# A change to a kernel

A Trainium2 kernel in raw Bass. Each change is traced through the code before it is run; then its result is given, and at the end why.

## The inputs

From the reference program:

~~~python
kernel_name = 'mk_adaln_d1_jaxref_r8_b07b06'
~~~

The reference program's inputs, by name, type and shape:

~~~text
L0_attn_x: float32 [4, 1024, 128]
L0_attn_A_log: float32 [128, 16]
L0_attn_B_param: float32 [128, 16]
L0_attn_C_param: float32 [128, 16]
L0_attn_log_dt: float32 [128]
L0_attn_in_w: float32 [256, 128]
L0_attn_in_b: float32 [256]
L0_attn_out_w: float32 [128, 128]
L0_attn_out_b: float32 [128]
L0_attn_ln_g: float32 [128]
L0_attn_ln_b: float32 [128]
L0_ffn_W_proj: float32 [128, 128]
L0_ffn_b_proj: float32 [128]
L0_ffn_W_gate: float32 [128, 8]
L0_ffn_W1: float32 [8, 128, 512]
L0_ffn_b1: float32 [8, 512]
L0_ffn_ln1_g: float32 [8, 512]
L0_ffn_ln1_b: float32 [8, 512]
L0_ffn_W2: float32 [8, 512, 128]
L0_ffn_b2: float32 [8, 128]
L0_ffn_ln_g: float32 [128]
L0_ffn_ln_b: float32 [128]
L0_c: float32 [4, 128]
L0_wmod: float32 [128, 768]
~~~

## The kernel

This version passes the check below. Parts that the changes do not touch are left out, as marked.

~~~python
import concourse.bass as bass
from concourse import mybir
from contextlib import ExitStack
FP32 = mybir.dt.float32
BF16 = mybir.dt.bfloat16
I32 = mybir.dt.int32
ALU = mybir.AluOpType
ACT = mybir.ActivationFunctionType
AX = mybir.AxisListType
P = 128
B, L, D = 4, 1024, 128
NS = 16
IC = L // P
NT = B * IC
HT = IC // 2
N = B * L
E, H = 8, 512
# ... lines 18 to 20 left out
QD = 32
JQ = P // QD
LN_EPS = 1e-5
LOG_LO = -18.420680743952367
PJ = D + E
# ... lines 26 to 37 left out
class Steps:
    def __init__(self, eng, sem):
        self.eng, self.sem, self.base, self.n = eng, sem, 0, 0
    def mark(self, ins):
        ins.then_inc(self.sem, 1)
        self.n += 1
        return self.now()
    def now(self):
        return self.base + self.n
    def settle(self, upto=None):
        self.eng.wait_ge(self.sem, self.now() if upto is None else upto)
# ... lines 49 to 54 left out
def adaln_program(nc, x, A_log, B_param, C_param, log_dt, in_w, in_b, out_w, out_b, ln_g, ln_b,
                  W_proj, b_proj, W_gate, W1, b1, ln1_g, ln1_b, W2, b2, f_ln_g, f_ln_b, c, wmod, out):
    k_pad = nc.dram_tensor("k_pad", [D, 2 * P], FP32, kind="Internal").ap()
    la_rows = nc.dram_tensor("la_rows", [D, NS], FP32, kind="Internal").ap()
    rows = nc.dram_tensor("rows", [N, 3 * D], FP32, kind="Internal").ap()
    out_rows = out.rearrange("b l d -> (b l) d")
    ctx = ExitStack()
    with ctx:
        def sb(name, shape, dt=FP32):
            return ctx.enter_context(nc.sbuf_tensor(name, shape, dt))
        def sem(name):
            return ctx.enter_context(nc.semaphore(name))
        X = sb("X", [P, B, IC, D])
# ... lines 68 to 70 left out
        BIG = sb("BIG", [P, TRING * 4 * JQ * P])
# ... lines 72 to 78 left out
        KN = BIG[:, 0:NS * P].rearrange("p (n l) -> p n l", n=NS)
        NR = sb("NR", [P, IC, D])
        NTt = sb("NTt", [P, IC, P])
        YT2 = V[:, 0:IC, :]
# ... lines 83 to 95 stand in the diff
        AL = sb("AL", [P, NS])
        BP = sb("BP", [P, NS])
# ... lines 98 to 101 left out
        LA32 = sb("LA32", [P, QD])
        CB32 = sb("CB32", [P, QD])
        LAT = sb("LAT", [P, QD])
        CBT = sb("CBT", [P, QD])
        AQ = sb("AQ", [P, QD])
        KP = sb("KP", [P, 2 * P])
        iota_d = sb("iota_d", [P, P])
        iota_d1 = sb("iota_d1", [P, P])
# ... lines 110 to 120 stand in the diff
        lngc = sb("lngc", [P, 1])
        lnbc = sb("lnbc", [P, 1])
# ... lines 123 to 132 stand in the diff
        part_in = sb("part_in", [3, 2 * D], BF16)
        part_out = sb("part_out", [3, D], BF16)
        part_pb = sb("part_pb", [3, B * PJ], BF16)
        below = sb("below", [3, 2])
# ... lines 137 to 201 left out
        st1 = sb("st1", [P, RING, 2, 6])
        mv1 = sb("mv1", [P, RING, 2, 2])
# ... lines 204 to 225 stand in the diff
        s_lb = sem("log_decay_broadcast")
        s_wst = sem("state_input_weights_ready")
        s_vl = sem("state_output_exponents_ready")
        s_v = sem("state_output_weights_ready")
        s_aq = sem("chunk_decay_ready")
        s_sbz = sem("block_states_zeroed")
# ... lines 232 to 241 stand in the diff
        s_r2e = sem("projection_weights_ready")
        s_gl = sem("final_gates_ready")
# ... lines 244 to 246 left out
        s_vx = sem("input_variances_ready")
        s_rx = sem("input_rstds_ready")
        s_vh = sem("modulated_variances_ready")
        s_rh = sem("modulated_rstds_ready")
        s_nb = sem("norm_shifts_ready")
# ... lines 252 to 297 left out
        s_x1 = sem("x1_ready")
        s_nl = sem("last_x1_rows_normed")
# ... lines 300 to 305 stand in the diff
            at = 2 if q in SPARE_BANK_UNITS else 6
            return PS[:, at:at + 2, :]
        def bc(ap, shape):
            return ap.to_broadcast(shape)
        def row_onehots(c):
            return nc.vector.tensor_tensor(OR[:, OHC * c:OHC * c + OHC], bc(iota_b[:].unsqueeze(1), [P, OHC, P]),
                                     bc(rowb[:, OHC * c:OHC * c + OHC].unsqueeze(2), [P, OHC, P]), ALU.is_equal)
        block = ctx.enter_context(nc.Block())
        @block.sync
        def _(sp):
            with nc.allow_non_contiguous_dma("small vectors"):
                for dst, src in ((AL[:], A_log), (LD[:], log_dt.rearrange("(d a) -> d a", a=1))):
                    sp.dma_start(dst, src).then_inc(s_ssm, 16)
# ... lines 319 to 334 stand in the diff
            sp.dma_start(Wst[:, 0:D * NS],
                         bass.AP(tensor=la_rows.tensor, offset=0, ap=[[0, P], [1, D * NS]])).then_inc(s_lb, 16)
            sp.wait_ge(s_kp, 1)
            sp.dma_start(k_pad, KP[:]).then_inc(s_kd, 16)
            for dst, src in ((gb1[:, 0, :], ln1_g.rearrange("e (k p) -> (e k) p", p=P)),
                             (gb1[:, 1, :], ln1_b.rearrange("e (k p) -> (e k) p", p=P)),
                             (b1n[:], b1.rearrange("e (k p) -> (e k) p", p=P)), (b2n[:], b2)):
                sp.dma_start(dst, src).then_inc(s_e, 16)
            for m, src in enumerate((f_ln_g, f_ln_b)):
                sp.dma_start(lngb[:, m, :], bass.AP(tensor=src.tensor, offset=0, ap=[[0, P], [1, D]])
                             ).then_inc(s_bc, 16)
            def toeplitz(k):
                for j in range(JQ):
                    src = bass.AP(tensor=k_pad.tensor, offset=(QD * j + 4 * k) * 2 * P,
                                  ap=[[1, P], [2 * P, 4], [1, P]])
                    sp.dma_start(T[:, SLOT[k], :, j, :], src).then_inc(s_t[k], 16)
            sp.wait_ge(s_kd, 16)
            for k in INSIDE[:TRING]:
                toeplitz(k)
            for k in range(TRING, 8):
                sp.wait_ge(s_in, k - TRING + 1)
                toeplitz(k)
            sp.wait_ge(s_y, 8)
            sp.dma_start(W1s, W1.rearrange("e d h -> d e h")).then_inc(s_w12, 16)
            sp.dma_start(W2s, W2.rearrange("e (k q) d -> q e k d", q=P)).then_inc(s_w12, 16)
            sp.wait_ge(s_b3, 2)
            for q in range(3):
                sp.dma_start(BR1[q:q + 1].rearrange("p e h -> p (e h)"), b1p[:, q, :]).then_inc(s_br, 16)
                sp.dma_start(BR2[q:q + 1].rearrange("p e d -> p (e d)"), b2p[:, q, :]).then_inc(s_br, 16)
            sp.wait_ge(s_gl, 1)
            for b in range(B):
                sp.dma_start(rows[b * L:(b + 1) * L, 2 * D:3 * D].rearrange("(i p) d -> p i d", p=P),
                             bc(GL[:, b:b + 1, :], [P, IC, D])).then_inc(s_xf, 16)
            for b in range(B):
                for h in range(2):
                    q, i = 2 * b + h, HT * h
                    at = b * L + i * P
                    sp.wait_ge(s_x1b, q + 1)
# ... lines 373 to 376 left out
                sp.wait_ge(s_pje, 2 * b + 2)
                sp.dma_start(rows[b * L:(b + 1) * L, 0:D].rearrange("(i p) d -> p i d", p=P),
                             XF[:, b * IC:(b + 1) * IC, :]).then_inc(s_xf, 16)
            sp.wait_ge(s_pre, 16 * 2 * B)
            for u in range(RING):
                sp.wait_ge(s_sc[u], 16 * (MAX_TILES // RING))
        @block.gpsimd
        def _(pool):
# ... lines 385 to 389 left out
            step.mark(g.memset(ident[:], 0.0))
# ... lines 391 to 393 left out
            count_up(part[:], 1, 0, 0, 1)
            count_up(left[:], 1, P - 1, 0, -1).then_inc(s_iota, 1)
            step.settle()
            g.affine_select(out=ident[:], in_=ident[:], pattern=[[-1, P]], compare_op=ALU.not_equal, fill=1.0,
# ... lines 398 to 403 stand in the diff
            pool.wait_ge(s_la, 2)
            def v_exponents(c):
                n = QD // 4
                g.tensor_tensor(V[:, c * n:c * n + n, :], bc(iota_d1[:].unsqueeze(1), [P, n, P]),
                                bc(LAT[:, c * n:c * n + n].unsqueeze(2), [P, n, P]), ALU.mult).then_inc(s_vl, 1)
            def rstd(w, h, ready, done, count):
                pool.wait_ge(ready, count)
                g.tensor_tensor(rs[:, w, h, :], ve[:, w, h, :], half[:, 0:HT], ALU.pow).then_inc(done, 1)
# ... lines 412 to 449 stand in the diff
            count_up(tiota_b[:], NT, 0, 1, 0)
            count_up(erev[:], E, E, -1, 0)
# ... lines 452 to 459 left out
            g.affine_select(out=lower[:], in_=onesb[:], pattern=[[1, P]], compare_op=ALU.is_gt, fill=0.0,
                            base=0, channel_multiplier=-1).then_inc(s_one, 1)
            pool.wait_ge(s_gl, 1)
            for q in range(2 * B):
# ... lines 464 to 468 left out
                g.tensor_tensor(Hh[:, u, i:i + HT], X[:, u, i:i + HT], bc(GLB[:, u:u + 1, :], [P, HT, D]),
                                ALU.add).then_inc(s_x1b, 1)
            for n, half_t in enumerate(HALVES):
                pool.wait_ge(s_ot, n + 1)
                g.tensor_tensor(OT[:, half_t, 1, :], OT[:, half_t, 0, :],
                                bc(tiota_b[:, half_t].unsqueeze(2), [P, NT // 2, MAX_TILES]),
                                ALU.mult).then_inc(s_ott, 1)
# ... lines 476 to 503 left out
        def _(act):
            a = nc.scalar
            with nc.allow_non_contiguous_dma("c transposed"):
# ... lines 507 to 537 stand in the diff
                q = 2 * b + h
                act.wait_ge(s_nb, before + q + 1)
                if clear:
                    act.wait_ge(turned, q - 1)
                for i in range(HT):
                    last = a.activation(NR[:, HT * h + i, :], tiles(src, b, h)[:, i, :], ACT.Identity,
                                        bias=nb[:, h, i:i + 1], scale=rs[:, 1, h, i:i + 1])
                last.then_inc(s_n, 1)
            def turned(b, h):
                act.wait_ge(s_tp, 2 * b + h + 1)
                a.copy(NTt[:, HT * h:HT * h + HT, :], PS[:, h, :]).then_inc(s_nt, 1)
            def split_uz(b, h):
                act.wait_ge(s_uz, 2 * b + h + 1)
                src = PS[:, 2 + 2 * h:4 + 2 * h, :].rearrange("p k (a c) -> p (k a) c", a=2)
# ... lines 552 to 558 stand in the diff
            split_uz(0, 0)
# ... lines 560 to 568 left out
            act.wait_ge(s_ptr, 2)
            a.copy(gb1T[:].rearrange("p m e k -> p (m e k)"), PS[:, 2, 0:2 * QD]).then_inc(s_etr, 1)
            act.wait_ge(s_vl, 4)
            a.activation(V[:], V[:], ACT.Exp).then_inc(s_v, 1)
# ... lines 573 to 580 left out
            for k in range(8):
# ... lines 582 to 584 left out
                dst = YS[:, k % 2, :, P - 1:P]
                dst = bass.AP(tensor=dst.tensor, offset=dst.offset, ap=[*dst.ap[:-1], [-1, P]])
                a.copy(dst, PS[:, k, :].rearrange("p (g q) -> p g q", g=4)).then_inc(s_ys, 1)
                if k == 1:
                    block_states(1)
            def gated(q):
# ... lines 591 to 594 left out
                a.copy(YT2[:, HT * h:HT * h + HT, :], PS[:, h, :]).then_inc(s_nt2, 1)
            def projected(q):
                act.wait_ge(s_pj, q + 1)
                src = proj_banks(q).rearrange("p k (a c) -> p (k a) c", a=2)
                a.copy(XF[:, HT * q:HT * q + HT, :], src[:, :, 0:D])
                a.copy(LG[:, HT * q:HT * q + HT, :], src[:, :, D:PJ]).then_inc(s_pje, 1)
# ... lines 601 to 618 left out
            for n, half_t in enumerate(HALVES):
                act.wait_ge(s_ot, n + 1)
                a.activation(OT[:, half_t, 2, :], OT[:, half_t, 0, :], ACT.Identity,
                             scale=part[:, 0:1]).then_inc(s_otp, 1)
            def copy_xt(t, u, first):
# ... lines 624 to 626 left out
                a.copy(XT[:, u, :], PS[:, 4, 0:P]).then_inc(s_xt, 1)
            def gelu(t, u, first):
# ... lines 629 to 632 left out
                for k in range(KC):
                    a.activation(AT[:, u, k, :], PS[:, 3, P * k:P * k + P], ACT.Gelu,
                                 bias=gb1T[:, 1, bass.ds(e, 1), k],
                                 scale=gb1T[:, 0, bass.ds(e, 1), k]).then_inc(s_a, 1)
# ... lines 637 to 649 left out
        def _(dve):
            v = nc.vector
            step = Steps(dve, s_dve)
            v.memset(LA32[:], 0.0)
            v.memset(CB32[:], 0.0)
            step.mark(v.memset(KP[:, P:2 * P], 0.0))
# ... lines 656 to 658 left out
            step.settle()
# ... lines 660 to 674 stand in the diff
                c = 4 * w + 2 * h
                v.memset(tick[:, c:c + 1], 0.0)
                for i in range(HT):
                    last = v.bn_stats(st[:, w, h, i, :], src[:, i, :])
                return last
            def row_means(w, h):
                c = 4 * w + 2 * h + 1
                v.memset(tick[:, c:c + 1], 0.0)
                for i in range(HT):
                    last = v.bn_aggr(mv[:, w, h, i, :], st[:, w, h, i, :])
                return last
            def row_vars(w, h):
                return v.tensor_scalar(ve[:, w, h, :], mv[:, w, h, :, 1], LN_EPS, None, ALU.add)
            def shifts(h):
                return v.scalar_tensor_tensor(nb[:, h, :], mv[:, 1, h, :, 0], -1.0, rs[:, 1, h, :],
# ... lines 690 to 715 stand in the diff
                    ins = v.scalar_tensor_tensor(dst[:, i, :], dst[:, i, :], rs[:, 0, h, i:i + 1], sa,
                                                 ALU.mult, ALU.add)
                shifted = step.mark(ins)
# ... lines 719 to 727 stand in the diff
                for m in range(2):
                    step.mark(v.tensor_copy(tmp, row))
                    step.settle()
                    step.mark(v.scalar_tensor_tensor(row, tmp, below[:, m:m + 1], row, ALU.mult, ALU.add))
                    step.settle()
# ... lines 733 to 754 stand in the diff
                modulate(b, 0)
# ... lines 756 to 758 left out
            step.mark(row_means(1, 1))
            step.settle()
# ... lines 761 to 788 stand in the diff
                step.settle()
# ... lines 790 to 803 left out
            three_parts(row_pb[:], part_pb[:], part_pb[:]).then_inc(s_r2e, 1)
            step.mark(v.memset(St[:, 0], 0.0))
            dve.wait_ge(s_aq, 1)
            for c2 in range(2):
# ... lines 808 to 819 left out
                v.tensor_tensor(S, S, bc(CBT[:, half_g].unsqueeze(2).unsqueeze(3), [P, 16, IC, B]),
                                ALU.mult).then_inc(s_st, 1)
# ... lines 822 to 827 left out
            for k in range(8):
                dve.wait_ge(s_yt, k + 1)
                zk = Z[:].rearrange("p i b (j g) -> p g j (i b)", g=QD)[:, 4 * k:4 * k + 4]
                src = PS[:, k, :].rearrange("p (g j m) -> p g j m", g=4, j=JQ)
                for g4 in range(4):
                    last = v.tensor_tensor(zk[:, g4], src[:, g4], zk[:, g4], ALU.mult)
                last.then_inc(s_yz, 1)
            def mixer_step(q, shift_earlier=True):
                b, h = q // 2, q % 2
                dve.wait_ge(s_op, q + 1)
                xb, hb = X[:, b, HT * h:HT * h + HT, :], Hh[:, b, HT * h:HT * h + HT, :]
                ps = PS[:, 2 + h, :].rearrange("p (i d) -> p i d", d=D)
                step.mark(v.tensor_tensor(ps, ps, hb, ALU.add))
# ... lines 841 to 847 stand in the diff
                step.settle()
                v.tensor_tensor(xb, ps, xb, ALU.add).then_inc(s_x1, 1)
# ... lines 850 to 852 left out
                step.mark(row_means(1, h))
                step.settle()
                row_vars(1, h).then_inc(s_vh, 1)
            def normed_here(q):
                h = q % 2
                dve.wait_ge(s_rh, 2 * B + q + 1)
# ... lines 859 to 973 left out
            def expert_step(t, k, rounds=None):
# ... lines 975 to 988 left out
                if not static or 1 <= t <= MAX_TILES:
# ... lines 990 to 992 left out
                    v.tensor_scalar(NH[:, w, :], PS[:, w, :], mv1[:, w, 0, 0:1], rs1[:, w, 0:1],
                                    ALU.subtract, ALU.mult).then_inc(s_nh, 1)
                token = XG[:, (k - RING - 1) % XRING]
                if final:
                    if rounds is not None:
                        dve.wait_ge(s_sc[w], 16 * rounds)
                    v.scalar_tensor_tensor(FO[:, w, :], PS[:, 5 + w, 0:D], mv1[:, w, 1, 0:1], token[:, 2 * D:3 * D],
                                           ALU.subtract, ALU.mult).then_inc(s_fo, 1)
# ... lines 1001 to 1006 left out
                if final:
                    dve.wait_ge(s_rsd1, t)
                    dve.wait_ge(s_fo, t - RING)
                    v.scalar_tensor_tensor(FO[:, w, :], FO[:, w, :], rs1[:, w, 1:2], token[:, D:2 * D],
                                           ALU.mult, ALU.add).then_inc(s_f, 1)
                if stats:
                    step.settle()
                    v.tensor_scalar(ve1[:, u, pairs], mv1[:, u, pairs, 1], LN_EPS, None, ALU.add).then_inc(s_var1, 1)
# ... lines 1015 to 1029 left out
        def _(pe):
            m = nc.tensor
            def fill(bank, rows, n):
# ... lines 1033 to 1069 stand in the diff
                pe.wait_ge(s_nt, q + 1)
                for i in range(HT):
                    dst = PS[:, 2 + 2 * h + i // 2, i % 2 * 256:i % 2 * 256 + 256]
# ... lines 1073 to 1083 stand in the diff
            with nc.tensor.Fori(1, B) as b:
                for h in range(2):
# ... lines 1086 to 1089 left out
            for b in range(B):
                last = m.matmul(pb_product(b), bc(cbsT[:, 0, b:b + 1], [P, 3]), WPG[:], start=True, stop=True)
            last.then_inc(s_r2, 1)
            pe.wait_ge(s_uze, 2 * B - 1)
            m.transpose(PS[:, 2, 0:QD], gb1[:, 0, :], ident[0:QD, 0:QD])
            m.transpose(PS[:, 2, QD:2 * QD], gb1[:, 1, :], ident[0:QD, 0:QD]).then_inc(s_ptr, 1)
            def inside(k):
                pe.wait_ge(s_t[k], 16 * JQ)
                for g in range(4 * k, 4 * k + 4):
                    for j in range(JQ):
                        last = m.matmul(PS[QD * j:QD * j + QD, k, g % 4 * P:g % 4 * P + P], Um[:, :, QD * j + g],
                                 T[:, SLOT[k], g % 4, j, :], start=(g % 4 == 0), stop=False, skip_group_check=True)
# ... lines 1102 to 1108 stand in the diff
                    d = QD * j + g
                    last = m.matmul(PS[QD * j:QD * j + QD, 6 + g // 16, g % 16 * QD:g % 16 * QD + QD],
                                    Wst[:, d * NS:d * NS + QD], Um[:, :, d], start=True, stop=True,
                                    skip_group_check=True)
# ... lines 1113 to 1127 left out
            for k in INSIDE[2:TRING]:
                if k == 2:
                    pe.wait_ge(s_etr, 2)
# ... lines 1131 to 1141 left out
            def gated_turn(q):
                for i in range(HT):
                    last = m.transpose(PS[:, q % 2, P * i:P * i + P], Z[:, HT * (q % 2) + i, q // 2, :], ident[:])
                last.then_inc(s_tp2, 1)
            def gated_out(q):
                h = q % 2
# ... lines 1148 to 1154 stand in the diff
                for i in range(HT):
                    last = m.matmul(PS[:, 2 + h, P * i:P * i + P], YT2[:, HT * h + i, :], outwT[:],
                                    start=False, stop=True, skip_group_check=True)
# ... lines 1158 to 1166 left out
            def project(q):
# ... lines 1168 to 1173 left out
                for k in range(2):
                    m.matmul(proj_banks(q)[:, k, :].rearrange("p (a c) -> p a c", a=2)[:, :, 0:PJ], ones3[:],
                             bc(part_pb[:, b * PJ:b * PJ + PJ].unsqueeze(1), [3, 2, PJ]), start=True, stop=False,
                             skip_group_check=True)
                pe.wait_ge(s_nt3, q + 1)
                for i in range(HT):
                    dst = proj_banks(q)[:, i // 2, i % 2 * 256:i % 2 * 256 + PJ]
                    last = m.matmul(dst, NTt[:, HT * (q % 2) + i, :], WPB[:, b, :], start=False, stop=True,
                                    skip_group_check=True)
                last.then_inc(s_pj, 1)
            def counts(k):
                a, n = RANGES[k]
                if k == 0:
                    pe.wait_ge(s_one, 2)
# ... lines 1188 to 1195 left out
            for q in range(2 * B + LAG + 1):
# ... lines 1197 to 1205 left out
                    project(n - 1)
                if 0 <= n < 2 * B and not early:
# ... lines 1208 to 1214 stand in the diff
            for t in range(NT):
                if t % (NT // 2) == 0:
# ... lines 1217 to 1224 left out
            def rows_in(t, k, rounds):
                pe.wait_ge(s_g[k], 16 * rounds)
                m.transpose(PS[:, 4, 0:P], XG[:, k, 0:D], ident[:]).then_inc(s_xp, 1)
# ... lines 1228 to 1242 left out
            def down(t, u, e, first):
                dst = PS[:, 5 + u, 0:D]
# ... lines 1245 to 1306 left out
~~~

## The check

Each version is built for the chip and then run in the instruction-level simulator with its race detector on. The run must end, and the outputs must be finite and agree with the reference within bounds. A version can fail by a data race, a semaphore race, a deadlock, NaN or inf, wrong values, a read of memory that it has not written, or a refusal by the build. The simulator fills memory that was never written with NaN and refuses most reads of bytes that still belong to an earlier tile.

## Change 1, to the kernel above

~~~diff
--- before.py
+++ after.py
@@ -83,13 +83,15 @@
         YS = sb("YS", [P, 2, 4, P])
         St = sb("St", [P, IC, QD, B])
         Stmp = sb("Stmp", [P, QD, B])
-        MOD = sb("MOD", [P, B, 4, D])
-        GT = YS[:, 0]
+        MOD = sb("MOD", [P, 2, B, D])
+        misc = sb("misc", [P, 2 * B + E])
+        GT = NTt[:, 0:B, :]
         GT2 = YS[:, 1]
         GL = sb("GL", [P, B, D])
         GLB = sb("GLB", [P, B, D])
         lngb = sb("lngb", [P, 2, D])
         scT = sb("scT", [P, B])
+        ecT = sb("ecT", [P, B])
         cT = sb("cT", [P, B])
         wm = St[:].rearrange("p i g b -> p (i g b)")[:, 0:6 * D].rearrange("p (m d) -> p m d", m=6)
         cbsT = sb("cbsT", [P, 2, B])
@@ -110,11 +112,12 @@
         left = sb("left", [P, 1])
         part = sb("part", [P, 1])
         ident = sb("ident", [P, P])
+        one_row = sb("one_row", [1, 3])
         lower = sb("lower", [P, P], BF16)
         onesb = sb("onesb", [P, P], BF16)
         ones3 = sb("ones3", [3, P], BF16)
-        inw = NR[:, 1:3, :]
-        outw = NR[:, 3, :]
+        inw = YS[:, 0, 0:2, :]
+        outw = YS[:, 0, 2, :]
         wpr = sb("wpr", [P, D])
         wgt = sb("wgt", [P, E])
         bpc = sb("bpc", [P, 1])
@@ -123,10 +126,11 @@
         inwT = sb("inwT", [P, 2 * D])
         inwG = sb("inwG", [P, 2 * D])
         outwT = sb("outwT", [P, D])
-        wprT = NR[:, 0, :]
+        wprT = YS[:, 0, 3, :]
         WPG = sb("WPG", [P, PJ])
         WPB = sb("WPB", [P, B, PJ])
         row_in = sb("row_in", [3, 2 * D])
+        row_low = sb("row_low", [3, 2 * D])
         row_out = sb("row_out", [3, D])
         row_pj = sb("row_pj", [3, PJ])
         row_pb = sb("row_pb", [3, B * PJ])
@@ -204,22 +208,27 @@
         rs1 = sb("rs1", [P, RING, 2])
         ve1 = sb("ve1", [P, RING, 2])
         PS = ctx.enter_context(nc.psum_tensor("PS", [P, 8, 512], FP32))
+        MODP = PS[:, 6:8, :].rearrange("p k (a m d) -> p (k a) m d", a=2, m=2)
         s_x = sem("x_loaded")
         s_ssm = sem("decay_params_loaded")
         s_bcp = sem("coefficients_loaded")
         s_c = sem("c_loaded")
         s_wm = sem("wmod_loaded")
         s_w0 = sem("in_weights_loaded")
+        s_w1 = sem("in_vectors_loaded")
         s_w = sem("mixer_weights_loaded")
         s_e = sem("expert_vectors_loaded")
         s_bc = sem("final_norm_rows_loaded")
         s_iota = sem("iotas_ready")
         s_id = sem("identity_ready")
         s_one = sem("ones_ready")
+        s_ec = sem("exp_c_ready")
         s_silu = sem("silu_c_ready")
         s_ea = sem("decay_exps_ready")
         s_la = sem("log_decay_ready")
         s_ke = sem("kernel_exps_ready")
+        s_cb = sem("kernel_factors_ready")
+        s_bel = sem("part_signs_ready")
         s_kp = sem("kernel_ready")
         s_kd = sem("kernel_in_dram")
         s_ld = sem("log_decay_in_dram")
@@ -232,10 +241,16 @@
         s_t = [sem(f"toeplitz_loaded{k}") for k in range(8)]
         s_ptr = sem("setup_transposed")
         s_etr = sem("setup_transposes_copied")
-        s_mod = sem("modulation_products")
-        s_me = sem("modulation_copied")
+        s_mod = sem("modulation_rows")
+        s_gp = sem("gate_products")
+        s_me = sem("gates_copied")
+        s_iwt = sem("in_weights_transposed")
+        s_iwc = sem("in_weights_copied")
+        s_rp = sem("in_bias_product")
+        s_rc = sem("in_bias_copied")
+        s_msc = sem("small_products_copied")
         s_inw = sem("in_weights_ready")
-        s_r1 = sem("in_bias_product")
+        s_r1 = sem("small_products")
         s_r1e = sem("in_bias_ready")
         s_wge = sem("router_weight_copied")
         s_r2 = sem("projection_bias_products")
@@ -300,6 +315,8 @@
         s_x1b = sem("x1_shifted")
         s_dve = sem("dve_steps")
         s_pool = sem("pool_steps")
+        def mod_row(b, m):
+            return MODP[:, bass.ds(b, 1), m, :].rearrange("p a d -> p (a d)")
         def pb_product(b):
             return PS[0:3, 0, 0:PJ] if b == B - 1 else PS[0:3, 1, 64 + b * PJ:64 + b * PJ + PJ]
         def proj_banks(q):
@@ -319,16 +336,13 @@
                 sp.dma_start(X[:, 0], x[0].rearrange("(i p) d -> p i d", p=P)).then_inc(s_x0, 16)
                 for dst, src in ((BP[:], B_param), (CP[:], C_param)):
                     sp.dma_start(dst, src).then_inc(s_bcp, 16)
-                for b in range(1, B):
-                    sp.dma_start(X[:, b], x[b].rearrange("(i p) d -> p i d", p=P)).then_inc(s_x, 16)
                 for dst, src in ((outw, out_w), (wpr[:], W_proj), (wgt[:], W_gate),
                                  (bpc[:], b_proj.rearrange("(d a) -> d a", a=1)),
-                                 (lngc[:], ln_g.rearrange("(d a) -> d a", a=1)),
-                                 (lnbc[:], ln_b.rearrange("(d a) -> d a", a=1)),
-                                 (row_in[:], bass.AP(tensor=in_b.tensor, offset=0, ap=[[0, 3], [1, 2 * D]])),
                                  (row_out[:], bass.AP(tensor=out_b.tensor, offset=0, ap=[[0, 3], [1, D]])),
                                  (row_pj[:, 0:D], bass.AP(tensor=b_proj.tensor, offset=0, ap=[[0, 3], [1, D]]))):
                     sp.dma_start(dst, src).then_inc(s_w, 16)
+                for b in range(1, B):
+                    sp.dma_start(X[:, b], x[b].rearrange("(i p) d -> p i d", p=P)).then_inc(s_x, 16)
             sp.wait_ge(s_la, 1)
             sp.dma_start(la_rows, LA32[:, 0:NS]).then_inc(s_ld, 16)
             sp.wait_ge(s_ld, 16)
@@ -398,6 +412,7 @@
                             base=0, channel_multiplier=1).then_inc(s_id, 1)
             g.memset(half[:], -0.5)
             g.memset(Wst[:, D * NS:], 0.0)
+            g.memset(one_row[:], 1.0)
             g.memset(ones3[:], 1.0).then_inc(s_one, 1)
             pool.wait_ge(s_iota, 1)
             pool.wait_ge(s_one, 1)
@@ -412,38 +427,54 @@
             def zero_states(q):
                 n = QD // B
                 g.memset(SBk[:, n * q:n * q + n].rearrange("p g j m -> p (g j m)"), 0.0).then_inc(s_sbz, 1)
-            v_exponents(0)
-            rstd(0, 0, s_vx, s_rx, 1)
-            v_exponents(1)
-            v_exponents(2)
-            rstd(0, 1, s_vx, s_rx, 2)
-            v_exponents(3)
-            def norm_step(q, h, clear):
-                if clear:
+            def norm_step(q, h):
+                if q > 2:
                     pool.wait_ge(s_n, q - 2)
                 rstd(1, 1 - h, s_vh, s_rh, q)
                 rstd(0, 1 - h, s_vx, s_rx, q + 2)
-                if q <= 2:
-                    half_n = slice(8 * (q - 1), 8 * q)
-                    step.mark(g.tensor_tensor(KN[:, half_n], KN[:, half_n],
-                                              bc(CB32[:, half_n].unsqueeze(2), [P, 8, P]), ALU.mult))
-                elif q <= 4:
-                    for n in (8,) if q == 3 else (4, 2):
-                        step.settle()
-                        step.mark(g.tensor_tensor(KN[:, 0:n], KN[:, 0:n], KN[:, n:2 * n], ALU.add))
-                    if q == 4:
-                        step.settle()
-                        g.tensor_tensor(KP[:, 0:P], KN[:, 0], KN[:, 1], ALU.add).then_inc(s_kp, 1)
+            def in_bias_parts():
+                pool.wait_ge(s_rc, 1)
+                pool.wait_ge(s_bel, 1)
+                for m in range(2):
+                    step.mark(g.tensor_copy(part_in[:], row_in[:]))
+                    step.settle()
+                    step.mark(g.tensor_tensor(row_low[:], part_in[:], bc(below[:, m:m + 1], [3, 2 * D]), ALU.mult))
+                    step.settle()
+                    step.mark(g.tensor_tensor(row_in[:], row_in[:], row_low[:], ALU.add))
+                    step.settle()
+                g.tensor_copy(part_in[:], row_in[:]).then_inc(s_r1e, 1)
+            def kernel_factors(k):
+                half_n = slice(8 * k, 8 * k + 8)
+                step.mark(g.tensor_tensor(KN[:, half_n], KN[:, half_n],
+                                          bc(CB32[:, half_n].unsqueeze(2), [P, 8, P]), ALU.mult))
+            def kernel_sum(n):
+                step.settle()
+                step.mark(g.tensor_tensor(KN[:, 0:n], KN[:, 0:n], KN[:, n:2 * n], ALU.add))
+            rstd(0, 0, s_vx, s_rx, 1)
+            pool.wait_ge(s_cb, 1)
+            pool.wait_ge(s_ke, 1)
+            kernel_factors(0)
+            rstd(0, 1, s_vx, s_rx, 2)
+            kernel_factors(1)
+            in_bias_parts()
+            kernel_sum(8)
+            norm_step(1, 1)
+            for n in (4, 2):
+                kernel_sum(n)
+            step.settle()
+            g.tensor_tensor(KP[:, 0:P], KN[:, 0], KN[:, 1], ALU.add).then_inc(s_kp, 1)
+            for q in range(2, 2 * B - 1):
+                norm_step(q, q % 2)
+                if q < 6:
+                    v_exponents(q - 2)
                 else:
-                    zero_states(q - 5)
-            pool.wait_ge(s_ke, 1)
-            for q in range(1, 2 * B - 1):
-                norm_step(q, q % 2, q > 2)
+                    zero_states(0)
             pool.wait_ge(s_n, 5)
             rstd(1, 0, s_vh, s_rh, 2 * B - 1)
-            zero_states(2)
+            zero_states(1)
             pool.wait_ge(s_n, 6)
             rstd(1, 1, s_vh, s_rh, 2 * B)
+            zero_states(2)
             zero_states(3)
             count_up(iota_b[:], P, 0, 1, 0)
             count_up(giota_b[:], MAX_TILES, 0, 1, 0)
@@ -507,31 +538,41 @@
                 act.dma_start(cT[:], c.rearrange("b d -> d b")).then_inc(s_c, 16)
             act.dma_start(wm, wmod.rearrange("k (m d) -> k m d", m=6)).then_inc(s_wm, 16)
             act.dma_start(inw, in_w.rearrange("(a p) d -> p a d", p=P)).then_inc(s_w0, 16)
+            with nc.allow_non_contiguous_dma("small vectors"):
+                for dst, src in ((lngc[:], ln_g.rearrange("(d a) -> d a", a=1)),
+                                 (lnbc[:], ln_b.rearrange("(d a) -> d a", a=1)),
+                                 (row_in[0:1], in_b.rearrange("(a e) -> a e", a=1))):
+                    act.dma_start(dst, src).then_inc(s_w1, 16)
             act.wait_ge(s_ssm, 32)
             a.activation(EA[:], AL[:], ACT.Exp)
             a.activation(DT[:], LD[:], ACT.Exp).then_inc(s_ea, 1)
             act.wait_ge(s_c, 16)
-            a.activation(scT[:], cT[:], ACT.Silu).then_inc(s_silu, 1)
-            for b in range(B):
-                act.wait_ge(s_mod, b + 1)
-                for m, one in ((0, 0.0), (1, 1.0), (2, 0.0)):
-                    last = a.activation(MOD[:, b, m, :], PS[:, 2 + b, m * D:m * D + D], ACT.Copy, bias=one)
-                last.then_inc(s_me, 1)
-            act.wait_ge(s_ptr, 1)
-            a.copy(inwT[:], PS[:, 0, 0:2 * D])
-            a.copy(outwT[:], PS[:, 0, 2 * D:3 * D])
-            a.copy(wprT, PS[:, 0, 3 * D:4 * D]).then_inc(s_etr, 1)
+            a.activation(ecT[:], cT[:], ACT.Exp, scale=-1.0).then_inc(s_ec, 1)
             act.wait_ge(s_la, 2)
             act.wait_ge(s_iota, 1)
             for n in range(NS):
                 last = a.activation(KN[:, n], iota_d[:], ACT.Exp, scale=LA32[:, n:n + 1])
             last.then_inc(s_ke, 1)
-            act.wait_ge(s_mod, B + 1)
-            a.copy(MOD[:, :, 3, :], PS[:, 6, :].rearrange("p (b d) -> p b d", b=B)).then_inc(s_me, 1)
             a.activation(AQ[:], LAT[:], ACT.Exp, scale=float(P)).then_inc(s_aq, 1)
+            act.wait_ge(s_iwt, 1)
+            act.wait_ge(s_w1, 48)
+            a.copy(inwT[:], PS[:, 0, 0:2 * D]).then_inc(s_iwc, 1)
+            a.activation(inwG[:], PS[:, 0, 0:2 * D], ACT.Copy, scale=lngc[:, 0:1]).then_inc(s_inw, 1)
+            act.wait_ge(s_ptr, 1)
+            a.copy(outwT[:], PS[:, 5, 0:D])
+            a.copy(wprT, PS[:, 5, D:2 * D]).then_inc(s_etr, 1)
+            act.wait_ge(s_rp, 1)
+            a.copy(row_in[:], PS[0:3, 4, 0:2 * D]).then_inc(s_rc, 1)
             act.wait_ge(s_lb, 16)
             a.activation(Wst[:, 0:D * NS], Wst[:, 0:D * NS], ACT.Exp,
                          scale=left[:, 0:1]).then_inc(s_wst, 1)
+            act.wait_ge(s_gp, 1)
+            for m in range(2):
+                last = a.copy(MOD[:, m].rearrange("p b d -> p (b d)"), PS[:, 2 + m, :])
+            last.then_inc(s_me, 1)
+            act.wait_ge(s_r1, 1)
+            a.copy(misc[:], PS[:, 4, 256:256 + 2 * B + E])
+            a.copy(row_pj[:, D:PJ], PS[0:3, 4, 272:280]).then_inc(s_msc, 1)
             def tiles(buf, b, h):
                 return buf[:, bass.ds(b, 1), HT * h:HT * h + HT, :].rearrange("p a i d -> p (a i) d")
             def normed(src, b, h, before, turned, clear):
@@ -552,7 +593,6 @@
                 a.copy(U[:, HT * h:HT * h + HT, bass.ds(b, 1), :].rearrange("p i a d -> p (i a) d"), src[:, :, 0:D])
                 a.activation(Z[:, HT * h:HT * h + HT, bass.ds(b, 1), :].rearrange("p i a d -> p (i a) d"),
                              src[:, :, D:2 * D], ACT.Silu).then_inc(s_uze, 1)
-            act.wait_ge(s_r1, 1)
             normed(Hh, 0, 0, 0, s_tp, False)
             turned(0, 0)
             normed(Hh, 0, 1, 0, s_tp, False)
@@ -660,15 +700,24 @@
             step.mark(v.tensor_scalar(EA[:], EA[:], DT[:, 0:1], -1.0, ALU.mult, ALU.mult))
             step.settle()
             v.tensor_scalar(LA32[:, 0:NS], EA[:], LOG_LO, 0.0, ALU.max, ALU.min).then_inc(s_la, 1)
+            dve.wait_ge(s_iota, 1)
+            for m in range(2):
+                last = v.tensor_scalar(below[:, m:m + 1], part[0:3], m + 0.5, -1.0, ALU.is_ge, ALU.mult)
+            last.then_inc(s_bel, 1)
+            dve.wait_ge(s_la, 1)
+            v.transpose(LAT[:], LA32[:]).then_inc(s_la, 1)
+            dve.wait_ge(s_ec, 1)
+            step.mark(v.tensor_scalar(ecT[:], ecT[:], 1.0, None, ALU.add))
+            step.settle()
+            step.mark(v.reciprocal(ecT[:], ecT[:]))
+            step.settle()
+            v.tensor_tensor(scT[:], cT[:], ecT[:], ALU.mult).then_inc(s_silu, 1)
             dve.wait_ge(s_bcp, 32)
             step.mark(v.tensor_scalar(CP[:], CP[:], DT[:, 0:1], None, ALU.mult))
             step.settle()
             step.mark(v.tensor_tensor(CB32[:, 0:NS], CP[:], BP[:], ALU.mult))
-            dve.wait_ge(s_la, 1)
-            step.settle()
-            step.mark(v.transpose(CBT[:], CB32[:]))
-            v.transpose(LAT[:], LA32[:]).then_inc(s_la, 1)
-            dve.wait_ge(s_iota, 1)
+            step.settle()
+            v.transpose(CBT[:], CB32[:]).then_inc(s_cb, 1)
             def tiles(buf, b, h):
                 return buf[:, bass.ds(b, 1), HT * h:HT * h + HT, :].rearrange("p a i d -> p (a i) d")
             def row_stats(src, w, h):
@@ -690,26 +739,25 @@
                                               ALU.mult, ALU.mult)
             def modulate(b, h, first=False, last=False):
                 q, o = 2 * b + h, 1 - h
-                before = step.now()
+                if not first:
+                    step.settle()
+                    step.mark(row_means(1, o))
+                    step.settle()
+                    row_vars(1, o).then_inc(s_vh, 1)
                 if not last:
                     sums_x = step.mark(row_stats(tiles(X, b + h, o), 0, o))
-                if not first:
-                    step.settle(before)
-                    means_h = step.mark(row_means(1, o))
-                if first:
-                    dve.wait_ge(s_me, 1)
                 src, dst = tiles(X, b, h), tiles(Hh, b, h)
-                ca1, sa = (MOD[:, bass.ds(b, 1), m, :].rearrange("p a d -> p (a d)") for m in (1, 0))
+                ca1, sa = mod_row(b, 1), mod_row(b, 0)
                 for i in range(HT):
                     ins = v.scalar_tensor_tensor(dst[:, i, :], src[:, i, :], mv[:, 0, h, i, 0:1], ca1,
                                                  ALU.subtract, ALU.mult)
                 scaled = step.mark(ins)
-                if not first:
-                    step.settle(means_h)
-                    row_vars(1, o).then_inc(s_vh, 1)
                 if not last:
                     step.settle(sums_x)
                     means_x = step.mark(row_means(0, o))
+                if not first:
+                    dve.wait_ge(s_rh, q)
+                    shifts(o).then_inc(s_nb, 1)
                 dve.wait_ge(s_rx, q + 1)
                 step.settle(scaled)
                 for i in range(HT):
@@ -719,9 +767,6 @@
                 if not last:
                     step.settle(means_x)
                     row_vars(0, o).then_inc(s_vx, 1)
-                if not first:
-                    dve.wait_ge(s_rh, q)
-                    shifts(o).then_inc(s_nb, 1)
                 step.settle(shifted)
                 step.mark(row_stats(dst, 1, h))
             def three_parts(row, part_row, tmp):
@@ -733,22 +778,13 @@
                 return v.tensor_copy(part_row, row)
             dve.wait_ge(s_x0, 16)
             step.mark(row_stats(tiles(X, 0, 0), 0, 0))
-            for m in range(2):
-                v.tensor_scalar(below[:, m:m + 1], part[0:3], m + 0.5, -1.0, ALU.is_ge, ALU.mult)
             step.settle()
             step.mark(row_means(0, 0))
             step.settle()
             row_vars(0, 0).then_inc(s_vx, 1)
+            dve.wait_ge(s_mod, B)
             modulate(0, 0, first=True)
-            dve.wait_ge(s_w, 144)
-            dve.wait_ge(s_etr, 1)
-            v.tensor_scalar(inwG[:], inwT[:], lngc[:, 0:1], None, ALU.mult).then_inc(s_inw, 1)
-            dve.wait_ge(s_r1, 1)
-            step.mark(v.tensor_tensor(row_in[:], row_in[:], PS[0:3, 7, 0:2 * D], ALU.add))
-            step.settle()
-            three_parts(row_in[:], part_in[:], part_in[:]).then_inc(s_r1e, 1)
             dve.wait_ge(s_x, 16 * (B - 1))
-            dve.wait_ge(s_me, B)
             with nc.vector.Fori(1, B) as b:
                 step.enter(b - 1, 12)
                 modulate(b - 1, 1)
@@ -761,28 +797,28 @@
             row_vars(1, 1).then_inc(s_vh, 1)
             dve.wait_ge(s_rh, 2 * B)
             shifts(1).then_inc(s_nb, 1)
-            step.mark(v.tensor_copy(cbsT[:, 0, :], PS[:, 7, 256:260]))
-            step.mark(v.tensor_scalar(cbsT[:, 1, :], PS[:, 7, 260:264], 1.0, None, ALU.add))
+            dve.wait_ge(s_msc, 1)
+            step.mark(v.tensor_copy(cbsT[:, 0, :], misc[:, 0:B]))
+            step.mark(v.tensor_scalar(cbsT[:, 1, :], misc[:, B:2 * B], 1.0, None, ALU.add))
             step.mark(v.tensor_copy(WPG[:, 0:D], wpr[:]))
-            step.mark(v.tensor_copy(WPG[:, D:PJ], PS[:, 7, 264:272]))
-            step.mark(v.tensor_copy(row_pj[:, D:PJ], PS[0:3, 7, 272:280]))
+            step.mark(v.tensor_copy(WPG[:, D:PJ], misc[:, 2 * B:2 * B + E]))
             step.settle()
             for b in range(B):
                 last = v.tensor_scalar(WPB[:, b, :], WPG[:], cbsT[:, 1, b:b + 1], None, ALU.mult)
             last.then_inc(s_wge, 1)
-            dve.wait_ge(s_me, B + 1)
-            for m in (2, 3):
-                step.mark(v.scalar_tensor_tensor(GT, MOD[:, :, m, :], -1.0, MOD[:, :, m, :], ALU.mult, ALU.max))
-                step.mark(v.tensor_scalar(GT2, MOD[:, :, m, :], 0.0, 2.0, ALU.is_ge, ALU.mult))
+            dve.wait_ge(s_me, 1)
+            for m in range(2):
+                step.mark(v.scalar_tensor_tensor(GT, MOD[:, m], -1.0, MOD[:, m], ALU.mult, ALU.max))
+                step.mark(v.tensor_scalar(GT2, MOD[:, m], 0.0, 2.0, ALU.is_ge, ALU.mult))
                 step.settle()
                 step.mark(v.tensor_scalar(GT2, GT2, -1.0, None, ALU.add))
                 step.mark(v.tensor_scalar(GT, GT, 0.25, None, ALU.max))
                 step.settle()
-                step.mark(v.tensor_tensor(MOD[:, :, m, :], GT, GT2, ALU.mult))
+                step.mark(v.tensor_tensor(MOD[:, m], GT, GT2, ALU.mult))
                 step.settle()
             dve.wait_ge(s_bc, 32)
-            v.tensor_tensor(GL[:], MOD[:, :, 3, :], bc(lngb[:, 0:1, :], [P, B, D]), ALU.mult)
-            v.tensor_tensor(GLB[:], MOD[:, :, 3, :], bc(lngb[:, 1:2, :], [P, B, D]), ALU.mult).then_inc(s_gl, 1)
+            v.tensor_tensor(GL[:], MOD[:, 1], bc(lngb[:, 0:1, :], [P, B, D]), ALU.mult)
+            v.tensor_tensor(GLB[:], MOD[:, 1], bc(lngb[:, 1:2, :], [P, B, D]), ALU.mult).then_inc(s_gl, 1)
             dve.wait_ge(s_e, 64)
             for nat, rest, parts in ((b1n, b1r, b1p), (b2n, b2r, b2p)):
                 step.mark(v.tensor_copy(parts[:, 0, :], nat[:]))
@@ -841,7 +877,7 @@
                 step.settle()
                 step.mark(v.tensor_scalar(ps, ps, 10.0, -10.0, ALU.min, ALU.max))
                 step.settle()
-                step.mark(v.tensor_tensor(ps, ps, bc(MOD[:, b, 2:3, :], [P, HT, D]), ALU.mult))
+                step.mark(v.tensor_tensor(ps, ps, bc(MOD[:, 0, b:b + 1, :], [P, HT, D]), ALU.mult))
                 if q:
                     dve.wait_ge(s_rh, 2 * B + q)
                     shifts(1 - h).then_inc(s_nb, 1)
@@ -1033,37 +1069,45 @@
                 for _ in range(n):
                     m.matmul(PS[:, bank, :], ident[:], rows, start=True, stop=True)
             pe.wait_ge(s_id, 1)
-            pe.wait_ge(s_w0, 16)
-            m.transpose(PS[:, 0, 0:D], inw[:, 0, :], ident[:])
-            m.transpose(PS[:, 0, D:2 * D], inw[:, 1, :], ident[:])
+            pe.wait_ge(s_one, 1)
             pe.wait_ge(s_silu, 1)
             pe.wait_ge(s_wm, 16)
             wmf = wm.rearrange("p m d -> p (m d)")
             for b in range(B):
-                m.matmul(PS[:, 2 + b, 0:3 * D], bc(scT[:, b:b + 1], [P, P]), wmf[:, 0:3 * D],
-                         start=True, stop=True).then_inc(s_mod, 1)
-            for b in range(B):
-                last = m.matmul(PS[:, 6, b * D:b * D + D], bc(scT[:, b:b + 1], [P, P]), wm[:, 5, :],
-                                start=True, stop=True)
-            last.then_inc(s_mod, 1)
-            pe.wait_ge(s_w, 144)
-            m.transpose(PS[:, 0, 2 * D:3 * D], outw, ident[:])
-            m.transpose(PS[:, 0, 3 * D:4 * D], wpr[:], ident[:]).then_inc(s_ptr, 1)
+                m.matmul(MODP[:, b].rearrange("p m d -> p (m d)"), bc(scT[:, b:b + 1], [P, P]), wmf[:, 0:2 * D],
+                         start=True, stop=False, skip_group_check=True)
+                m.matmul(MODP[:, b, 1, :], ones3[0:1, :], ones3[0:1, :], start=False, stop=True,
+                         skip_group_check=True).then_inc(s_mod, 1)
+            pe.wait_ge(s_w0, 16)
+            m.transpose(PS[:, 0, 0:D], inw[:, 0, :], ident[:])
+            m.transpose(PS[:, 0, D:2 * D], inw[:, 1, :], ident[:]).then_inc(s_iwt, 1)
+            for k, col in enumerate((2, 5)):
+                for b in range(B):
+                    last = m.matmul(PS[:, 2 + k, b * D:b * D + D], bc(scT[:, b:b + 1], [P, P]), wm[:, col, :],
+                                    start=True, stop=True)
+            last.then_inc(s_gp, 1)
+            pe.wait_ge(s_w, 96)
+            m.transpose(PS[:, 5, 0:D], outw, ident[:])
+            m.transpose(PS[:, 5, D:2 * D], wpr[:], ident[:]).then_inc(s_ptr, 1)
+            pe.wait_ge(s_iwc, 1)
+            pe.wait_ge(s_w1, 48)
+            m.matmul(PS[0:3, 4, 0:2 * D], bc(lnbc[:], [P, 3]), inwT[:], start=True, stop=False, skip_group_check=True)
+            m.matmul(PS[0:3, 4, 0:2 * D], one_row[:], row_in[0:1, :], start=False, stop=True,
+                     skip_group_check=True).then_inc(s_rp, 1)
             pe.wait_ge(s_etr, 1)
-            m.matmul(PS[0:3, 7, 0:2 * D], bc(lnbc[:], [P, 3]), inwT[:], start=True, stop=True)
-            m.matmul(PS[:, 7, 256:260], wm[:, 3, :], scT[:], start=True, stop=True)
-            m.matmul(PS[:, 7, 260:264], wm[:, 4, :], scT[:], start=True, stop=True)
-            m.matmul(PS[:, 7, 264:272], wprT, wgt[:], start=True, stop=True)
-            m.matmul(PS[0:3, 7, 272:280], bc(bpc[:], [P, 3]), wgt[:], start=True, stop=True).then_inc(s_r1, 1)
+            m.matmul(PS[:, 4, 256:260], wm[:, 3, :], scT[:], start=True, stop=True)
+            m.matmul(PS[:, 4, 260:264], wm[:, 4, :], scT[:], start=True, stop=True)
+            m.matmul(PS[:, 4, 264:272], wprT, wgt[:], start=True, stop=True)
+            m.matmul(PS[0:3, 4, 272:280], bc(bpc[:], [P, 3]), wgt[:], start=True, stop=True).then_inc(s_r1, 1)
             def rows_turn(h, q):
                 pe.wait_ge(s_n, q + 1)
                 for i in range(HT):
                     last = m.transpose(PS[:, h, P * i:P * i + P], NR[:, HT * h + i, :], ident[:])
                 last.then_inc(s_tp, 1)
-                fill(6, X[:, 0, 0:HT].rearrange("p i d -> p (i d)"), 1)
             def in_products(h, q, clear):
                 if clear:
                     pe.wait_ge(s_uze, q - 1)
+                fill(2 + 2 * h, X[:, 0, 0:HT].rearrange("p i d -> p (i d)"), 1)
                 for k in range(2):
                     m.matmul(PS[:, 2 + 2 * h + k, :].rearrange("p (a c) -> p a c", a=2), ones3[:],
                              bc(part_in[:].unsqueeze(1), [3, 2, 2 * D]), start=True, stop=False, skip_group_check=True)
@@ -1073,11 +1117,11 @@
                     last = m.matmul(dst, NTt[:, HT * h + i, :], inwG[:], start=False, stop=True, skip_group_check=True)
                 last.then_inc(s_uz, 1)
             pe.wait_ge(s_x0, 16)
-            fill(1, X[:, 0, 0:HT].rearrange("p i d -> p (i d)"), 11)
-            pe.wait_ge(s_me, B)
+            fill(1, X[:, 0, 0:HT].rearrange("p i d -> p (i d)"), 6)
+            pe.wait_ge(s_me, 1)
+            pe.wait_ge(s_msc, 1)
             pe.wait_ge(s_inw, 1)
             pe.wait_ge(s_r1e, 1)
-            pe.wait_ge(s_one, 1)
             for h in range(2):
                 rows_turn(h, h)
                 in_products(h, h, False)
@@ -1102,7 +1146,6 @@
                 last.then_inc(s_in, 1)
             pe.wait_ge(s_uze, 2 * B)
             pe.wait_ge(s_wst, 1)
-            pe.wait_ge(s_me, B + 1)
             Um = U[:].rearrange("p i b d -> p (i b) d")
             for g in range(QD):
                 for j in range(JQ):
@@ -1148,7 +1191,7 @@
                 if q >= 2:
                     pe.wait_ge(s_x1, q - 1)
                 if q <= LAG:
-                    fill(6, MOD[:, 0].rearrange("p m d -> p (m d)"), 1)
+                    fill(6, MOD[:, 0].rearrange("p b d -> p (b d)"), 1)
                 m.matmul(PS[:, 2 + h, :].rearrange("p (i d) -> p i d", i=HT), ones3[:],
                          bc(part_out[:].unsqueeze(1), [3, HT, D]), start=True, stop=False, skip_group_check=True)
                 pe.wait_ge(s_nt2, q + 1)
@@ -1208,7 +1251,7 @@
                     rows_turn2(n)
                 if n == 2 * B - 1:
                     counts(0)
-            spare = MOD[:, 0].rearrange("p m d -> p (m d)")
+            spare = MOD[:, 0].rearrange("p b d -> p (b d)")
             fill(4, spare, 2)
             counts(1)
             fill(4, spare, 8)
~~~

### Trace

1. The hunks in order.
   - Buffers: `MOD` becomes [P,2,B,D]; `misc`, `ecT`, `one_row` and `row_low` are new; `GT` moves from `YS[:,0]` to `NTt[:,0:B,:]`; `inw`, `outw` and `wprT` move from `NR` to `YS[:,0]`.
   - PSUM and semaphores: `MODP` views banks 6 and 7. New semaphores include `s_w1`, `s_ec`, `s_cb`, `s_bel`, `s_gp`, `s_iwt`, `s_iwc`, `s_rp`, `s_rc` and `s_msc`.
   - sync: the `s_w` list shrinks to six DMAs, and the X loads follow it.
   - gpsimd: `one_row` memset; a new order of `rstd`, the KN products, `in_bias_parts` and `v_exponents`.
   - scalar: three DMAs on `s_w1`; Exp replaces Silu; copies from banks 0, 5, 4, 2 and 3.
   - vector: silu by reciprocal, `modulate` reading PSUM, setup tail reading `misc`, gates in `GT`.
   - tensor: modulation rows in banks 6/7, gates in 2/3, turns in 0/5, small products in 4; fills move.

2. Do the modulation rows hold the right values? For b=0, the first matmul has start=True on bank 6 columns 0-255; the ones product then adds 1 at columns 128-255 with start=False. For b=1, start=True clears the bits of bank 6 but not its data, as the Trainium skill's PSUM page states, and b=0 is already finished. The pair b=2, 3 repeats this in bank 7. `mod_row(b, 1)` is 1 plus the product and `mod_row(b, 0)` the bare product, as before. `s_mod` reaches 4 and vector waits for `B`=4. Each `scalar_tensor_tensor` has one PSUM tensor. Values and order hold.

3. Does the silu chain hang? Scalar waits `s_c`, writes `ecT` and raises `s_ec`. Vector reaches its wait after `s_la` 2, which needs only `s_ssm`, `s_ea` and its own steps. The add, reciprocal and product have a settle between them; `s_silu` then frees tensor. cT/(1+exp(-cT)) is silu. No cycle.

4. Counts. `s_w`: outw, wpr, wgt, bpc, row_out, row_pj give 96, matching `wait_ge(s_w, 96)`. `s_w1`: three give 48. `step.enter(b - 1, 12)`: a middle `modulate` marks means, sums_x, scaled, means_x, shifted and row_stats, six; two calls give 12. All agree.

5. Does pool stall? `in_bias_parts` waits `s_rc`, which needs `s_rp`, which needs `s_iwc` and `s_w1`; none needs pool's later `s_rh`. `rstd(0, 1, s_vx, s_rx, 2)` comes before it and its input comes from the first `modulate`. `norm_step(1, 1)` then serves `s_rh` 1 for the loop. `CBT` now raises `s_cb` only, but pool waits `s_cb` before raising `s_rx` 2, which vector waits. This does not hang.

6. Bank 4. Tensor issues
   `m.matmul(PS[0:3, 4, 0:2 * D], one_row[:], ... ).then_inc(s_rp, 1)`, then `pe.wait_ge(s_etr, 1)`, then `m.matmul(PS[:, 4, 256:260], wm[:, 3, :], scT[:], ...)`.
   Scalar issues
   `a.copy(wprT, PS[:, 5, D:2 * D]).then_inc(s_etr, 1)`, then `act.wait_ge(s_rp, 1)`, then `a.copy(row_in[:], PS[0:3, 4, 0:2 * D]).then_inc(s_rc, 1)`.
   Is tensor's write at column 256 held until scalar has read columns 0-255? The values: `s_rp`=1 lets scalar read; `s_etr`=1 was raised by the copy before that read. So with both at 1, tensor writes bank 4 over 128 partitions while scalar reads partitions 0-2 of bank 4. The quadrant 0-31 is shared.

7. Does another wait separate them? Only pool waits `s_rc`, and tensor's next wait that depends on pool is `s_r1e`, after all four bank-4 products. The printed hunk from `s_rp` to `s_r1` is complete; its only wait is `s_etr`. The columns are disjoint, but the Trainium skill's PSUM page says that two engines in one bank and quadrant collide even at disjoint columns, and asks for a guard by bank. Nothing gives one. The old code kept its bank 7 products together and read them only after `s_r1`. On the ordinary schedule the two start close together, since the release of tensor and the release of scalar both come from `s_etr` and `s_rp`. This suspicion stays open as an unordered bank conflict.

8. `GT` in `NTt[:,0:4,:]`. Who else uses those bytes? Scalar's `turned(b, 0)` writes `NTt[:, 0:4, :]` and tensor's `in_products` reads them. The last such half is q=6. Vector reaches the first `GT` write after `dve.wait_ge(s_rh, 2 * B)`, `s_msc` 1 and `s_me` 1. `s_rh` 8 comes from pool after `pool.wait_ge(s_n, 6)`, so normalisation of q=5 is known finished. `turned` for q=6 waits for transposes that follow `s_n` 7. So vector's `v.scalar_tensor_tensor(GT, MOD[:, m], ...)` has no edge to scalar's write for q=6, nor to tensor's read of it, which would be seen through `s_uz` 7 or `s_uze` 7. The hunk is contiguous there and shows no such wait. The old `GT` in `YS[:,0]` had no such neighbours. Timing may keep vector late, but no semaphore does. A second unordered pair.

9. `YS[:,0]` as weight storage: `inw`, `outw` and `wprT` are last read by tensor before `s_r1`; YS is next written in the mixer (`GT2` uses `YS[:,1]`), past `s_msc`. That closes.

10. Other banks. Banks 2/3: tensor's next write, the fill in `in_products`, follows `pe.wait_ge(s_me, 1)`. Bank 0: both scalar reads end at `s_inw`, which tensor waits before `rows_turn`. Bank 5: read before `s_etr`; its next writer follows `s_msc`. Banks 6/7: the `Wst` products follow `s_uze` 8, after the last `modulate`. `one_row` is set before `ones3` on the same pool cores and partition 0, under `s_one`. `row_low` is written before it is read. These are sound.

11. Weighing: no hang, wrong value or refusal shows in the printed lines. Two unordered pairs remain: scalar's read of bank 4 against tensor's products in it, met first and in the setup, and `GT` over `NTt` later. The bank 4 pair does not depend on a hidden line. The forecast is a data race, most likely reported as the bank 4 conflict.

Verdict before the run: it fails with a data race (chance of passing: 6 in 100).

### Result

The version failed with a data race.

~~~text
PsumBankConflict: PSUM bank conflict (core 0): Activation READ(PS) and the earlier PE WRITE(PS) both use PSUM bank 4, partitions 0-31, and nothing orders them: the earlier instruction is PE instruction #26 and engine Activation is only synchronized with PE instructions through #22.
Prior Instruction I-2994 :  PE Matmult out=[dt.float32@PS_set+2320:[[4096, 3], [1, 8]]] in=[dt.float32@wgt_set:[[8, 128], [1, 8]], dt.float32@bpc_set:[[1, 128], [0, 3]]] start_tensor_calc=True stop_tensor_calc=True tile_size=(128, 32) tile_position=(0, 0)  update:S[small_products]++1
Current Instruction I-742 : ACT TensorCopy wait:S[in_bias_product]>=1 out=[dt.float32@row_in_set:[[256, 3], [1, 256]]] in=[dt.float32@PS_set+2048:[[4096, 3], [1, 256]]]  update:S[in_bias_copied]++1
~~~

## Trying a fix

Steps 6 and 7 found this fault: PE instruction #26 raises `small_products` and ends the bank 4 products, while Activation's read is ordered only after PE #22. A wait on `s_rc` before those products supplies the order. Step 8's `GT` overlap with `NTt` is mended too.

~~~diff
--- before.py
+++ after.py
@@ -86,5 +86,5 @@
         MOD = sb("MOD", [P, 2, B, D])
         misc = sb("misc", [P, 2 * B + E])
-        GT = NTt[:, 0:B, :]
+        GT = YS[:, 0]
         GT2 = YS[:, 1]
         GL = sb("GL", [P, B, D])
@@ -1096,4 +1096,5 @@
                      skip_group_check=True).then_inc(s_rp, 1)
             pe.wait_ge(s_etr, 1)
+            pe.wait_ge(s_rc, 1)
             m.matmul(PS[:, 4, 256:260], wm[:, 3, :], scT[:], start=True, stop=True)
             m.matmul(PS[:, 4, 260:264], wm[:, 4, :], scT[:], start=True, stop=True)
~~~

Scalar raises `s_rc` after waits on `s_etr` and `s_rp` only, both raised or enabled before tensor blocks, so the wait closes bank 4 without a cycle. `GT` returns to `YS[:, 0]`, whose weights tensor last reads before `s_r1`; vector arrives through `s_msc`. Later writers of `YS` rest on the order the passing kernel had, likely intact in the left-out lines. A second hidden race in the rearranged setup is the main remaining risk. Chance of passing: 85 in 100.

The patched version passed the check.

The run confirms that the patched version passes the check; it was not run on a chip. The `s_rc` wait cures the bank 4 fault. The sentence above that scalar raises `s_rc` after waits on `s_etr` and `s_rp` only is wrong: scalar raises `s_etr` itself, and before `s_rc` it waits on `s_ssm`, `s_c`, `s_la`, `s_iota`, `s_iwt`, `s_w1`, `s_ptr` and `s_rp`. None of these needs an instruction that tensor issues after the new wait, so there is still no cycle. The wait gives up the overlap of the four small products with scalar's `row_in` copy. Moving them and both `s_msc` copies to bank 5 should keep it. The `GT` hunk takes one line of the change back; no run tested it alone, and it leans on left-out guards of `YS`.

## Why change 1 failed

The deciding rule is the checker's own, and the Trainium skill's PSUM page agrees: a TensorE write and a ScalarE read in one bank and quadrant collide even at disjoint columns, giving an error status and mostly wrong data. A run on the chip would be affected whenever the two accesses overlap in time. Before the change all these products shared bank 7 and were read only after `s_r1`.

The trace in hindsight. Steps 6 and 7 decided it.

Step 3 is false: "needs only `s_ssm`, `s_ea` and its own steps". Vector's `dve.wait_ge(s_iota, 1)` stands before the transpose that raises `s_la` to 2, so pool's `s_iota` is needed too; no cycle follows.

Step 7's "start close together" is a guess about timing.

Step 8's pair, `GT` over `NTt`, stays untested: the failing run's message names only the bank 4 conflict, and the patched version removed both at once. The pair is likely real on the printed lines, though parts of the loops are left out. The patched version does not have it, since `GT` is back in `YS[:, 0]`. The weights now kept there are last read before `s_r1`, and vector's wait on `s_msc` follows that.

To carry over. When a change splits PSUM products into groups read at different times, check for each bank and quadrant that the reader of the first group is waited for before tensor writes the next group there, even in other columns.
